# Graph layer: neighbour max pooling, normalisation and multi-head attention over adjacency

A Trainium2 kernel in raw Bass, and a series of changes to it. Each change is traced through the code, then its result is given.

The kernel handles 8192 nodes as 64 tiles of 128 rows. The scalar engine casts each adjacency tile to bf16, and the vector engine turns it into a list of up to 64 neighbour numbers plus a count; every eight tiles form a window that the tensor engine sorts by count with one-hot matmuls into `records`. For each sorted tile the vector engine copies a record into one of four `stage` buffers, Pool gathers neighbour rows by indirect DMA, the other engines take the maximum, normalise and project, and Pool scatters rows to `attn_table`. A `verdict` then picks a sparse softmax-attention pass over the same lists, or a dense pass over all nodes when a list does not represent its adjacency row. Named semaphores order the engines and DMAs, and `stepper` makes the vector engine wait on its own instructions.

## The inputs

The reference program's inputs, by name, type and shape:

~~~text
x: float32 [8192, 128]
adj: int32 [8192, 8192]
L1_gnn_W: float32 [128, 128]
L1_gnn_a: float32 [1, 4, 64]
~~~

## The kernel

This version passes the check below.

~~~python
from contextlib import ExitStack
import concourse.bass as bass
import concourse.mybir as mybir
NODES = 8192
FEAT = 128
HEADS = 4
HDIM = FEAT // HEADS
ROWS = 128
TILES = NODES // ROWS
CHUNK = 128
CHUNKS = NODES // CHUNK
SLOTS = 64
ROUNDS = SLOTS // 8
GROW = FEAT + HEADS
WINDOW = 8
PLACES = WINDOW * ROWS
LEAD = WINDOW + 2
COUNT, NODE, NODE1 = SLOTS, SLOTS + 1, SLOTS + 2
RECORD = SLOTS + 3
LEVELS = [*range(26, 46), 48, 52, 56, 60, 64]
DIGIT = 128
BLOCK = SLOTS
BLOCKS = NODES // BLOCK
EPS = 1e-5
SLOPE = 0.2
MASKED = 9.0e15
PAD_SCORE = -1.0e17
ALL = 16
def gnn_program(nc, x, adj, weight, attn, out):
    f32, bf16, i32, u32 = mybir.dt.float32, mybir.dt.bfloat16, mybir.dt.int32, mybir.dt.uint32
    ALU, ACT, AX = mybir.AluOpType, mybir.ActivationFunctionType, mybir.AxisListType
    node_table = nc.dram_tensor("node_table", (NODES + 1, FEAT), f32).ap()
    attn_table = nc.dram_tensor("attn_table", (NODES + 1, GROW), f32).ap()
    mid = nc.dram_tensor("mid", (NODES, FEAT), f32).ap()
    ctx = ExitStack()
    with ctx:
        def sb(name, shape, dt=f32):
            return ctx.enter_context(nc.sbuf_tensor(name, shape, dt))
        def ps(name, shape):
            return ctx.enter_context(nc.psum_tensor(name, shape, f32))
        def sem(name):
            return ctx.enter_context(nc.semaphore(name))
        adj_in = [sb(f"adj_in{b}", [ROWS, NODES], i32) for b in range(2)]
        keys = sb("keys", [ROWS, NODES], bf16)
        gath = [sb(f"gath{b}", [ROWS, SLOTS, GROW]) for b in range(2)]
        records = sb("records", [ROWS, TILES, RECORD], u32)
        stage = [sb(f"stage{s}", [ROWS, RECORD], u32) for s in range(4)]
        built = sb("built", [ROWS, WINDOW, RECORD])
        node_number = sb("node_number", [ROWS, TILES, 2])
        tie = sb("tie", [ROWS, WINDOW])
        sort_key = sb("sort_key", [ROWS, WINDOW])
        int_space = [sb(f"int_space{d}", [ROWS, max(CHUNKS * 8, WINDOW * RECORD)], u32) for d in range(2)]
        built_int, digit_int = (v[:, 0:WINDOW * RECORD].rearrange("p (k r) -> p k r", r=RECORD) for v in int_space)
        cand, cand_base = (v[:, 0:CHUNKS * 8].bitcast(f32).rearrange("p (c k) -> p c k", k=8) for v in int_space)
        digits = [sb(f"digits{d}", [ROWS, WINDOW, RECORD], bf16) for d in range(2)]
        place = sb("place", [ROWS, WINDOW])
        place_number = sb("place_number", [ROWS, PLACES], mybir.dt.int16)
        onehot = sb("onehot", [ROWS, WINDOW, PLACES], bf16)
        key_diag = onehot[:, 0:2, :].rearrange("p k n -> p (k n)").bitcast(f32).rearrange("p (k r) -> p k r", r=ROWS)
        column_number = sb("column_number", [ROWS, CHUNK], bf16)
        chunk_base = sb("chunk_base", [ROWS, CHUNKS])
        is_nb = sb("is_nb", [ROWS, SLOTS])
        square_sum = sb("square_sum", [ROWS, TILES])
        listed = sb("listed", [ROWS, TILES])
        x_t = [sb(f"x_t{b}", [ROWS, FEAT]) for b in range(2)]
        mid_t = [sb(f"mid_t{b}", [ROWS, FEAT]) for b in range(2)]
        row_t = [sb(f"row_t{b}", [ROWS, GROW]) for b in range(2)]
        src_score = sb("src_score", [ROWS, TILES, HEADS])
        nb_max = sb("nb_max", [ROWS, FEAT])
        bn = sb("bn", [ROWS, 6])
        mean_var = sb("mean_var", [ROWS, 2])
        std = sb("std", [ROWS, 1])
        rstd = sb("rstd", [ROWS, 1])
        shift = sb("shift", [ROWS, 1])
        normed = sb("normed", [ROWS, FEAT])
        normed_T = sb("normed_T", [FEAT, ROWS])
        stat = sb("stat", [ROWS, TILES])
        stat_r = sb("stat_r", [ROWS, TILES])
        eps_t = sb("eps_t", [ROWS, 1])
        quarter = sb("quarter", [ROWS, 1])
        ones = sb("ones", [ROWS, ROWS])
        ident = sb("ident", [ROWS, ROWS])
        w_cat = sb("w_cat", [FEAT, FEAT + 2 * HEADS])
        w_T = sb("w_T", [FEAT, FEAT])
        a_blocks = sb("a_blocks", [FEAT, 2 * HEADS])
        pad_row = sb("pad_row", [1, GROW])
        score = sb("score", [ROWS, HEADS, SLOTS])
        prob = sb("prob", [ROWS, HEADS, SLOTS])
        peak = sb("peak", [ROWS, HEADS])
        total = sb("total", [ROWS, HEADS])
        agg = sb("agg", [ROWS, FEAT])
        neg = sb("neg", [ROWS, FEAT])
        neg_exp = sb("neg_exp", [ROWS, FEAT])
        pos = sb("pos", [ROWS, FEAT])
        out_t = [sb(f"out_t{b}", [ROWS, FEAT]) for b in range(2)]
        bad = sb("bad", [ROWS, TILES])
        empty = sb("empty", [ROWS, TILES])
        bad_row = sb("bad_row", [ROWS, 1])
        bad_count = sb("bad_count", [1, 1], i32)
        peak_new = sb("peak_new", [ROWS, HEADS])
        rescale = sb("rescale", [ROWS, HEADS])
        part = sb("part", [ROWS, FEAT])
        part_sum = sb("part_sum", [ROWS, HEADS])
        p_keys = ps("p_keys", [ROWS, PLACES])
        p_sorted = ps("p_sorted", [ROWS, WINDOW, ROWS])
        p_T = ps("p_T", [FEAT, ROWS])
        p_row = ps("p_row", [ROWS, FEAT + 2 * HEADS])
        p_w = ps("p_w", [FEAT, FEAT])
        p_small = ps("p_small", [FEAT, 2 * HEADS + 1])
        p_a = p_small[:, 0:2 * HEADS]
        p_bad = p_small[0:1, 2 * HEADS:]
        weights_loaded = sem("weights_loaded")
        a_zeroed = sem("a_zeroed")
        a_loaded = sem("a_loaded")
        all_x_loaded = sem("all_x_loaded")
        const_made = sem("const_made")
        pad_made = sem("pad_made")
        setup = sem("setup")
        var_made = sem("var_made")
        std_made = sem("std_made")
        nodes_normed = sem("nodes_normed")
        nodes_relued = sem("nodes_relued")
        nodes_stored = sem("nodes_stored")
        wT_done = sem("wT_done")
        wT_copied = sem("wT_copied")
        wa_done = sem("wa_done")
        w_ready = sem("w_ready")
        adj_loaded = [sem(f"adj_loaded{b}") for b in range(2)]
        cast_done = sem("cast_done")
        squares_done = sem("squares_done")
        keys_used = sem("keys_used")
        build_step = sem("build_step")
        diag_made = sem("diag_made")
        keys_spread = sem("keys_spread")
        onehots_made = sem("onehots_made")
        sorted_done = sem("sorted_done")
        records_made = sem("records_made")
        list_ready = sem("list_ready")
        dve_holds = sem("dve_holds")
        gathered = [sem(f"gathered{b}") for b in range(2)]
        buffers_free = sem("buffers_free")
        max_made = sem("max_made")
        pool_holds = sem("pool_holds")
        post_step = sem("post_step")
        tile_var = sem("tile_var")
        tile_std = sem("tile_std")
        shift_made = sem("shift_made")
        mid_made = sem("mid_made")
        tile_normed = sem("tile_normed")
        transposed = sem("transposed")
        T_copied = sem("T_copied")
        projected = sem("projected")
        row_made = sem("row_made")
        scattered = [sem(f"scattered{b}") for b in range(2)]
        mid_stored = [sem(f"mid_stored{b}") for b in range(2)]
        check_step = sem("check_step")
        bad_row_made = sem("bad_row_made")
        bad_summed = sem("bad_summed")
        verdict = sem("verdict")
        stage_ready = sem("stage_ready")
        attn_gathered = [sem(f"attn_gathered{b}") for b in range(2)]
        attn_buffers_free = sem("attn_buffers_free")
        agg_made = sem("agg_made")
        out_ready = sem("out_ready")
        attn_step = sem("attn_step")
        score_made = sem("score_made")
        prob_made = sem("prob_made")
        neg_made = sem("neg_made")
        neg_exped = sem("neg_exped")
        mid_loaded = [sem(f"mid_loaded{b}") for b in range(2)]
        out_made = sem("out_made")
        dense_out_stored = sem("dense_out_stored")
        dense_x_loaded = sem("dense_x_loaded")
        dense_row_stored = sem("dense_row_stored")
        dense_adj_loaded = sem("dense_adj_loaded")
        dense_mask_free = sem("dense_mask_free")
        dense_loaded = [sem(f"dense_loaded{b}") for b in range(2)]
        dense_free = sem("dense_free")
        dense_step = sem("dense_step")
        dense_score = sem("dense_score")
        dense_exp = sem("dense_exp")
        block = ctx.enter_context(nc.Block())
        adj_rows = adj.rearrange("(t p) n -> t p n", p=ROWS)
        x_rows = x.rearrange("(t p) f -> t p f", p=ROWS)
        mid_rows = mid.rearrange("(t p) f -> t p f", p=ROWS)
        out_rows = out.rearrange("(t p) f -> t p f", p=ROWS)
        attn_rows = attn_table[1:NODES + 1, :].rearrange("(t p) f -> t p f", p=ROWS)
        node_blocks = node_table[1:NODES + 1, :].rearrange("(c k) f -> c k f", k=BLOCK)
        attn_blocks = attn_table[1:NODES + 1, :].rearrange("(c k) f -> c k f", k=BLOCK)
        all_x = gath[0][:, 0:TILES, 0:FEAT]
        all_sq = gath[1][:, 0:TILES, 0:FEAT]
        class Tile:
            def __init__(self, v, j):
                self.v, self.j = v, j
                self.number = WINDOW * v + j
                self.half = (WINDOW // 2) * v + j // 2
                self.b, self.s, self.k = j % 2, j % 4, j % WINDOW
                self.window = v + j // WINDOW
            def plus(self, d):
                return Tile(self.v, self.j + d)
        def tile_of(rows, t):
            return rows[bass.ds(t, 1), :, :].rearrange("o p f -> (o p) f")
        def column(tensor, t):
            return tensor[:, bass.ds(t, 1), :].rearrange("p o c -> p (o c)")
        def stepper(engine, semaphore):
            count = [0]
            engine.sem_clear(semaphore)
            def step(ins):
                count[0] += 1
                ins.then_inc(semaphore, 1)
                engine.wait_ge(semaphore, count[0])
            return step
        def steps(engine, body):
            for j in range(LEAD):
                body(Tile(0, j), None)
            turns = (TILES - 2 * WINDOW) // WINDOW
            with engine.Fori(0, turns) as v:
                for j in range(WINDOW):
                    body(Tile(v, j + LEAD), Tile(v, j))
            for j in range(turns * WINDOW, TILES):
                body(Tile(0, j + LEAD) if j + LEAD < TILES else None, Tile(0, j))
        def sorted_tiles(engine, body, per_turn=WINDOW):
            with engine.Fori(0, TILES // WINDOW - 1) as v:
                for j in range(WINDOW):
                    body(Tile(v, j))
            for j in range(TILES - WINDOW, TILES):
                body(Tile(0, j))
        def level_of(slot):
            return max([level for level in LEVELS if level <= slot], default=0)
        def by_level(engine, length, levels, body):
            if len(levels) == 1:
                body(levels[0])
                return
            mid_level = len(levels) // 2
            with engine.If(length <= levels[mid_level - 1]):
                by_level(engine, length, levels[:mid_level], body)
            with engine.Else():
                by_level(engine, length, levels[mid_level:], body)
        def longest(engine, s):
            return engine.value_load(stage[s][0:1, COUNT:COUNT + 1], min_val=0, max_val=SLOTS)
        @block.sync
        def _(sp):
            sp.sem_inc(squares_done, 2)
            sp.dma_start(all_x, x.rearrange("(t p) f -> p t f", p=ROWS)).then_inc(all_x_loaded, ALL)
            sp.dma_start(w_cat[:, 0:FEAT], weight).then_inc(weights_loaded, ALL)
            sp.wait_ge(a_zeroed, 1)
            for h in range(HEADS):
                for col, lo in ((h, HDIM), (HEADS + h, 0)):
                    sp.dma_start(a_blocks[h * HDIM:(h + 1) * HDIM, col:col + 1],
                                 attn[0, h, lo:lo + HDIM].unsqueeze(1)).then_inc(a_loaded, ALL)
            def load_adj(n):
                sp.wait_ge(squares_done, n.number + 1)
                sp.dma_start(adj_in[n.b][:], tile_of(adj_rows, n.number)).then_inc(adj_loaded[n.b], ALL)
            for j in range(2):
                load_adj(Tile(0, j))
            sp.wait_ge(nodes_relued, 1)
            sp.dma_start(node_table[1:NODES + 1, :].rearrange("(t p) f -> p t f", p=ROWS), all_x).then_inc(nodes_stored, ALL)
            def turn(n, q):
                if n is not None and not (isinstance(n.v, int) and n.number + 2 >= TILES):
                    load_adj(n.plus(2))
                if q is not None:
                    sp.wait_ge(mid_made, q.number + 1)
                    sp.dma_start(tile_of(mid_rows, q.number), mid_t[q.b][:]).then_inc(mid_stored[q.b], ALL)
            steps(sp, turn)
            for b in range(2):
                sp.wait_ge(mid_stored[b], ALL * (1 + TILES // 2))
            sp.wait_ge(verdict, 1)
            bad_rows = sp.value_load(bad_count[0:1, 0:1], min_val=0, max_val=ROWS)
            with sp.If(bad_rows == 0):
                sp.sem_inc(out_made, 2)
                def load_mid(q):
                    sp.wait_ge(out_made, q.number + 1)
                    sp.dma_start(mid_t[q.b][:], tile_of(mid_rows, q.number)).then_inc(mid_loaded[q.b], ALL)
                sorted_tiles(sp, load_mid)
            with sp.Else():
                def dense_blocks(t_all, rows_of, width):
                    with sp.Fori(0, BLOCKS // 2) as c2:
                        for b in range(2):
                            n = t_all * BLOCKS + 2 * c2 + b
                            sp.wait_ge(dense_free, n + 1)
                            src = rows_of[bass.ds(2 * c2 + b, 1), :, :].rearrange("o k f -> (o k) f")
                            sp.dma_start(gath[b][:, :, 0:width], src.unsqueeze(0).to_broadcast([ROWS, BLOCK, width])).then_inc(dense_loaded[b], ALL)
                for b in range(2):
                    sp.wait_ge(scattered[b], ALL * (1 + TILES // 2))
                with sp.Fori(0, TILES) as t:
                    sp.wait_ge(dense_mask_free, t + 1)
                    sp.dma_start(adj_in[0][:], tile_of(adj_rows, t)).then_inc(dense_adj_loaded, ALL)
                    sp.dma_start(x_t[0][:], tile_of(x_rows, t)).then_inc(dense_x_loaded, ALL)
                    dense_blocks(t, node_blocks, FEAT)
                    sp.wait_ge(mid_made, t + TILES + 1)
                    sp.dma_start(tile_of(mid_rows, t), mid_t[0][:]).then_inc(mid_stored[0], ALL)
                    sp.wait_ge(row_made, t + TILES + 1)
                    sp.dma_start(tile_of(attn_rows, t), row_t[0][:]).then_inc(dense_row_stored, ALL)
                sp.wait_ge(mid_stored[0], ALL * (1 + TILES // 2 + TILES))
                sp.wait_ge(dense_row_stored, ALL * (1 + TILES))
                with sp.Fori(0, TILES) as t:
                    sp.wait_ge(dense_mask_free, t + TILES + 1)
                    sp.dma_start(adj_in[0][:], tile_of(adj_rows, t)).then_inc(dense_adj_loaded, ALL)
                    sp.dma_start(mid_t[0][:], tile_of(mid_rows, t)).then_inc(mid_loaded[0], ALL)
                    dense_blocks(t + TILES, attn_blocks, GROW)
                    sp.wait_ge(out_made, t + 1)
                    sp.dma_start(tile_of(out_rows, t), out_t[0][:]).then_inc(dense_out_stored, ALL)
                sp.wait_ge(dense_out_stored, ALL * (1 + TILES))
        @block.gpsimd
        def _(pool):
            pool.memset(a_blocks[:], 0.0).then_inc(a_zeroed, 1)
            def numbers(tensor, pattern, base, step):
                pool.iota(tensor, pattern=pattern, base=base, channel_multiplier=step,
                          allow_small_or_imprecise_dtypes=True).then_inc(const_made, 1)
            numbers(column_number[:], [[1, CHUNK]], 1, 0)
            numbers(chunk_base[:], [[CHUNK, CHUNKS]], 0, 0)
            numbers(node_number[:], [[ROWS, TILES], [1, 2]], 0, 1)
            numbers(place_number[:], [[1, PLACES]], 0, 0)
            numbers(tie[:], [[ROWS, WINDOW]], 0, 1)
            pool.memset(ident[:], 0.0).then_inc(const_made, 1)
            pool.wait_ge(const_made, 6)
            pool.affine_select(out=ident[:], in_=ident[:], compare_op=ALU.not_equal, fill=1.0, base=0,
                               pattern=[[-1, ROWS]], channel_multiplier=1).then_inc(const_made, 1)
            pool.memset(eps_t[:], EPS).then_inc(const_made, 1)
            pool.memset(quarter[:], -0.25).then_inc(const_made, 1)
            pool.memset(ones[:], 1.0).then_inc(const_made, 1)
            pool.memset(pad_row[:, 0:FEAT], 0.0).then_inc(pad_made, 1)
            pool.memset(pad_row[:, FEAT:GROW], PAD_SCORE).then_inc(pad_made, 1)
            pool.wait_ge(pad_made, 2)
            pool.dma_start(node_table[0:1, :], pad_row[:, 0:FEAT]).then_inc(scattered[0], ALL)
            pool.dma_start(attn_table[0:1, :], pad_row[:, :]).then_inc(scattered[1], ALL)
            pool.wait_ge(nodes_stored, ALL)
            for b in range(2):
                pool.wait_ge(scattered[b], ALL)
            def gather_row(dst, table, s, col, done):
                pool.indirect_dma_start(dst, None, table, bass.IndirectOffsetOnAxis(ap=stage[s][:, col:col + 1], axis=0)).then_inc(done, ALL)
            def gather(table, width, q, done):
                length = longest(pool, q.s)
                def slots_from(first):
                    if first == SLOTS:
                        return
                    with pool.If(length > level_of(first)):
                        end = min(first + 8, SLOTS)
                        for k in range(first, end):
                            if level_of(k) == level_of(first):
                                gather_row(gath[q.b][:, k, 0:width], table, q.s, k, done)
                                continue
                            with pool.If(length > level_of(k)):
                                gather_row(gath[q.b][:, k, 0:width], table, q.s, k, done)
                            with pool.Else():
                                pool.nop()
                        slots_from(end)
                    with pool.Else():
                        pool.nop()
                for k in range(LEVELS[0]):
                    gather_row(gath[q.b][:, k, 0:width], table, q.s, k, done)
                slots_from(LEVELS[0])
            def gather_max(q):
                pool.wait_ge(buffers_free, q.number + 1)
                pool.sem_inc(pool_holds, 1)
                pool.wait_ge(list_ready, q.number + 1)
                pool.sem_inc(pool_holds, 1)
                gather_row(x_t[q.b][:], x, q.s, NODE, gathered[q.b])
                gather(node_table, FEAT, q, gathered[q.b])
            def scatter_row(q):
                pool.wait_ge(row_made, q.number + 1)
                pool.sem_inc(pool_holds, 1)
                pool.indirect_dma_start(attn_table, bass.IndirectOffsetOnAxis(ap=stage[q.s][:, NODE1:NODE1 + 1], axis=0),
                                        row_t[q.b][:], None).then_inc(scattered[q.b], ALL)
            def turn(q):
                if not (isinstance(q.v, int) and q.number == TILES - 1):
                    gather_max(q.plus(1))
                scatter_row(q)
            gather_max(Tile(0, 0))
            sorted_tiles(pool, turn)
            pool.wait_ge(verdict, 1)
            bad_rows = pool.value_load(bad_count[0:1, 0:1], min_val=0, max_val=ROWS)
            with pool.If(bad_rows == 0):
                for b in range(2):
                    pool.wait_ge(scattered[b], ALL * (1 + TILES // 2))
                def gather_attn(q):
                    pool.wait_ge(attn_buffers_free, q.number + 1)
                    pool.sem_inc(pool_holds, 1)
                    pool.wait_ge(stage_ready, q.number + 1)
                    pool.sem_inc(pool_holds, 1)
                    gather(attn_table, GROW, q, attn_gathered[q.b])
                def scatter_out(q):
                    pool.wait_ge(out_ready, q.number + 1)
                    pool.sem_inc(pool_holds, 1)
                    pool.indirect_dma_start(out, bass.IndirectOffsetOnAxis(ap=stage[q.s][:, NODE:NODE + 1], axis=0),
                                            out_t[q.b][:], None).then_inc(scattered[q.b], ALL)
                def attn_turn(q):
                    if not (isinstance(q.v, int) and q.number == TILES - 1):
                        gather_attn(q.plus(1))
                    scatter_out(q)
                gather_attn(Tile(0, 0))
                sorted_tiles(pool, attn_turn)
                for b in range(2):
                    pool.wait_ge(scattered[b], ALL * (1 + TILES))
            with pool.Else():
                pool.nop()
        @block.tensor
        def _(pe):
            pe.wait_ge(const_made, 10)
            pe.wait_ge(weights_loaded, ALL)
            nc.tensor.transpose(p_w[:], w_cat[:, 0:FEAT], ident[:]).then_inc(wT_done, 1)
            pe.wait_ge(wT_copied, 1)
            pe.wait_ge(a_loaded, ALL * 2 * HEADS)
            nc.tensor.matmul(p_a, w_T[:], a_blocks[:], start=True, stop=True).then_inc(wa_done, 1)
            pe.wait_ge(w_ready, 1)
            def sort_window(w):
                pe.wait_ge(diag_made, w + 1)
                diag = key_diag.rearrange("p k r -> p (k r)")
                for c in range(0, PLACES, 512):
                    last = nc.tensor.matmul(p_keys[:, c:c + 512], ones[:], diag[:, c:c + 512], start=True, stop=True)
                last.then_inc(keys_spread, 1)
                pe.wait_ge(records_made, w + 1)
                pe.wait_ge(onehots_made, w + 1)
                terms = [(k, d) for k in range(WINDOW) for d in range(2)]
                for q in range(WINDOW):
                    for k, d in terms:
                        last = nc.tensor.matmul(p_sorted[:, q, 0:RECORD], onehot[:, k, q * ROWS:(q + 1) * ROWS],
                                                digits[d][:, k, :], start=(k, d) == terms[0], stop=(k, d) == terms[-1])
                last.then_inc(sorted_done, 1)
            def project(s):
                pe.wait_ge(tile_normed, s + 1)
                nc.tensor.transpose(p_T[:], normed[:], ident[:]).then_inc(transposed, 1)
                pe.wait_ge(T_copied, s + 1)
                nc.tensor.matmul(p_row[:], normed_T[:], w_cat[:], start=True, stop=True).then_inc(projected, 1)
            def turn(n, q):
                if n is not None and n.k == WINDOW - 1:
                    sort_window(n.window)
                if q is not None:
                    project(q.number)
            steps(pe, turn)
            pe.wait_ge(bad_row_made, 1)
            nc.tensor.matmul(p_bad, bad_row[:], ones[:, 0:1], start=True, stop=True).then_inc(bad_summed, 1)
            pe.wait_ge(verdict, 1)
            bad_rows = pe.value_load(bad_count[0:1, 0:1], min_val=0, max_val=ROWS)
            with pe.If(bad_rows == 0):
                pe.nop()
            with pe.Else():
                with pe.Fori(0, TILES) as t:
                    project(t + TILES)
        @block.scalar
        def _(act):
            act.sem_inc(keys_used, 1)
            act.sem_inc(records_made, 1)
            act.wait_ge(const_made, 10)
            act.wait_ge(wT_done, 1)
            nc.scalar.activation(w_T[:], p_w[:], ACT.Copy).then_inc(wT_copied, 1)
            act.wait_ge(wa_done, 1)
            act.wait_ge(weights_loaded, ALL)
            nc.scalar.activation(w_cat[:, FEAT:], p_a, ACT.Copy).then_inc(w_ready, 1)
            act.wait_ge(var_made, 1)
            nc.scalar.activation(stat_r[:], stat[:], ACT.Sqrt, bias=eps_t[:], scale=1.0 / FEAT).then_inc(std_made, 1)
            def cast(n):
                act.wait_ge(adj_loaded[n.b], ALL * (n.half + 1))
                act.wait_ge(keys_used, n.number + 1)
                nc.scalar.activation(keys[:], adj_in[n.b][:], ACT.Copy).then_inc(cast_done, 1)
            def square(n):
                act.wait_ge(cast_done, n.number + 1)
                nc.scalar.activation(adj_in[n.b][:].bitcast(f32), adj_in[n.b][:], ACT.Square, bias=quarter[:],
                                     accum_out=square_sum[:, bass.ds(n.number, 1)]).then_inc(squares_done, 1)
            def norm_and_row(t, s, b, stored, value):
                act.wait_ge(tile_var, s + 1)
                nc.scalar.activation(std[:], mean_var[:, 1:2], ACT.Sqrt, bias=eps_t[:]).then_inc(tile_std, 1)
                act.wait_ge(shift_made, s + 1)
                nc.scalar.activation(normed[:], mid_t[b][:], ACT.Relu, bias=shift[:], scale=rstd[:]).then_inc(tile_normed, 1)
                act.wait_ge(transposed, s + 1)
                nc.scalar.activation(normed_T[:], p_T[:], ACT.Copy).then_inc(T_copied, 1)
                act.wait_ge(projected, s + 1)
                act.wait_ge(stored, value)
                nc.scalar.activation(row_t[b][:], p_row[:, 0:GROW], ACT.Copy)
                nc.scalar.activation(column(src_score, t), p_row[:, GROW:], ACT.Copy).then_inc(row_made, 1)
            cast(Tile(0, 0))
            square(Tile(0, 0))
            act.wait_ge(nodes_normed, 1)
            nc.scalar.activation(all_x, all_x, ACT.Relu).then_inc(nodes_relued, 1)
            def turn(n, q):
                more = n is not None and not (isinstance(n.v, int) and n.number + 1 >= TILES)
                if more:
                    cast(n.plus(1))
                if n is not None and n.k == WINDOW - 1:
                    act.wait_ge(sorted_done, n.window + 2)
                    nc.scalar.activation(records[:, bass.ds(n.window * WINDOW, WINDOW), :], p_sorted[:, :, 0:RECORD],
                                         ACT.Copy).then_inc(records_made, 1)
                if q is not None:
                    norm_and_row(q.number, q.number, q.b, scattered[q.b], ALL * (q.half + 1))
                if more:
                    square(n.plus(1))
            steps(act, turn)
            act.wait_ge(verdict, 1)
            bad_rows = act.value_load(bad_count[0:1, 0:1], min_val=0, max_val=ROWS)
            def elu_exp(t):
                act.wait_ge(neg_made, t + 1)
                nc.scalar.activation(neg_exp[:], neg[:], ACT.Exp).then_inc(neg_exped, 1)
            with act.If(bad_rows == 0):
                with act.Fori(0, TILES) as t:
                    act.wait_ge(score_made, t + 1)
                    nc.scalar.activation(prob[:], score[:], ACT.Exp).then_inc(prob_made, 1)
                    elu_exp(t)
            with act.Else():
                act.sem_inc(dense_row_stored, ALL)
                for b in range(2):
                    act.wait_ge(scattered[b], ALL * (1 + TILES // 2))
                with act.Fori(0, TILES) as t:
                    norm_and_row(t, t + TILES, 0, dense_row_stored, ALL * (t + 1))
                with act.Fori(0, TILES) as t:
                    with act.Fori(0, BLOCKS) as c:
                        act.wait_ge(dense_score, t * BLOCKS + c + 1)
                        nc.scalar.activation(prob[:], score[:], ACT.Exp)
                        nc.scalar.activation(rescale[:], peak[:], ACT.Exp).then_inc(dense_exp, 1)
                    elu_exp(t)
        @block.vector
        def _(dve):
            V = nc.vector
            dve.sem_inc(buffers_free, 2)
            dve.sem_inc(sorted_done, 1)
            for b in range(2):
                dve.sem_inc(mid_stored[b], ALL)
            step = stepper(dve, setup)
            step(V.memset(score[:], 0.0))
            dve.wait_ge(all_x_loaded, ALL)
            step(V.tensor_reduce(stat[:], all_x, AX.X, ALU.add))
            step(V.tensor_scalar(stat[:], stat[:], 1.0 / FEAT, None, ALU.mult))
            mean_b = stat[:].unsqueeze(2).to_broadcast([ROWS, TILES, FEAT])
            step(V.tensor_tensor(all_x, all_x, mean_b, ALU.subtract))
            step(V.tensor_tensor(all_sq, all_x, all_x, ALU.mult))
            V.tensor_reduce(stat[:], all_sq, AX.X, ALU.add).then_inc(var_made, 1)
            dve.wait_ge(std_made, 1)
            step(V.reciprocal(stat_r[:], stat_r[:]))
            rstd_b = stat_r[:].unsqueeze(2).to_broadcast([ROWS, TILES, FEAT])
            V.tensor_tensor(all_x, all_x, rstd_b, ALU.mult).then_inc(nodes_normed, 1)
            dve.wait_ge(const_made, 10)
            def build(n):
                step = stepper(dve, build_step)
                dve.wait_ge(cast_done, n.number + 1)
                by_chunk = keys[:].rearrange("p (c n) -> p c n", n=CHUNK)
                step(V.tensor_tensor(by_chunk, by_chunk,
                                     column_number[:].unsqueeze(1).to_broadcast([ROWS, CHUNKS, CHUNK]), ALU.mult))
                for c in range(CHUNKS):
                    last = V.max(cand[:, c, :], by_chunk[:, c, :])
                last.then_inc(keys_used, 1)
                dve.wait_ge(keys_used, n.number + 2)
                base_b = chunk_base[:].unsqueeze(2).to_broadcast([ROWS, CHUNKS, 8])
                step(V.scalar_tensor_tensor(cand_base, cand, 0.0, base_b, ALU.is_gt, ALU.mult))
                step(V.tensor_tensor(cand, cand, cand_base, ALU.add))
                flat = cand.rearrange("p c k -> p (c k)")
                for r in range(ROUNDS):
                    eight = built[:, n.k, 8 * r:8 * r + 8]
                    step(V.max(eight, flat))
                    if r < ROUNDS - 1:
                        step(V.match_replace(flat, eight, flat, 0.0))
                step(V.tensor_scalar(is_nb[:], built[:, n.k, 0:SLOTS], 0.0, 0.0, ALU.is_gt, ALU.add,
                                     accum_out=built[:, n.k, COUNT:COUNT + 1]))
            def rank_window(w):
                step = stepper(dve, build_step)
                first = w * WINDOW
                V.tensor_copy(listed[:, bass.ds(first, WINDOW)], built[:, :, COUNT])
                V.tensor_copy(built[:, :, NODE:NODE1 + 1], node_number[:, bass.ds(first, WINDOW), :])
                step(V.scalar_tensor_tensor(sort_key[:], built[:, :, COUNT], float(PLACES), tie[:], ALU.mult, ALU.add))
                dve.wait_ge(sorted_done, w + 1)
                V.tensor_tensor(key_diag, ident[:].unsqueeze(1).to_broadcast([ROWS, WINDOW, ROWS]),
                                sort_key[:].unsqueeze(2).to_broadcast([ROWS, WINDOW, ROWS]), ALU.mult).then_inc(diag_made, 1)
                dve.wait_ge(keys_spread, w + 1)
                for k in range(WINDOW):
                    last = V.tensor_scalar(onehot[:, k, :], p_keys[:], sort_key[:, k:k + 1], 0.0, ALU.is_gt, ALU.add,
                                           accum_out=place[:, k:k + 1])
                step(last)
                for k in range(WINDOW):
                    V.tensor_scalar(onehot[:, k, :], place_number[:], place[:, k:k + 1], None, ALU.is_equal)
                step(V.tensor_copy(built_int, built[:]))
                for d, bits in enumerate((NODES * 2 - DIGIT, DIGIT - 1)):
                    step(V.tensor_scalar(digit_int, built_int, bits, None, ALU.bitwise_and))
                    step(V.tensor_copy(digits[d][:], digit_int))
                dve.sem_inc(onehots_made, 1)
            def stage_record(q):
                dve.wait_ge(records_made, q.window + 2)
                if not (isinstance(q.v, int) and q.number < 4):
                    dve.wait_ge(scattered[q.b], ALL * q.half)
                V.tensor_copy(stage[q.s][:], column(records, q.number)).then_inc(list_ready, 1)
            def post(s, b, stored_before, step):
                dve.wait_ge(mid_stored[b], stored_before)
                V.tensor_tensor(mid_t[b][:], x_t[b][:], nb_max[:], ALU.add).then_inc(mid_made, 1)
                dve.wait_ge(mid_made, s + 1)
                step(V.bn_stats(bn[:], mid_t[b][:]))
                V.bn_aggr(mean_var[:], bn[:]).then_inc(tile_var, 1)
                dve.wait_ge(tile_std, s + 1)
                step(V.reciprocal(rstd[:], std[:]))
                V.scalar_tensor_tensor(shift[:], mean_var[:, 0:1], -1.0, rstd[:], ALU.mult, ALU.mult).then_inc(shift_made, 1)
            expected = [dve.alloc_register(f"expected{b}") for b in range(2)]
            for b in range(2):
                dve.reg_mov(expected[b], 0)
            def landed(b, done, dmas):
                dve.reg_add(expected[b], expected[b], ALL * dmas)
                dve.wait_ge(done, dve.snap(expected[b]))
                dve.sem_inc(dve_holds, 1)
            def maximum(q):
                step = stepper(dve, post_step)
                dve.wait_ge(list_ready, q.number + 1)
                dve.sem_inc(dve_holds, 1)
                length = longest(dve, q.s)
                def with_slots(slots):
                    landed(q.b, gathered[q.b], slots + 1)
                    V.tensor_reduce(nb_max[:], gath[q.b][:, 0:slots, 0:FEAT].rearrange("p k f -> p f k"),
                                    AX.X, ALU.max).then_inc(max_made, 1)
                by_level(dve, length, LEVELS, with_slots)
                dve.wait_ge(max_made, q.number + 1)
                post(q.number, q.b, ALL * (q.half + 1), step)
                dve.wait_ge(mid_made, q.number + 1)
                dve.sem_inc(buffers_free, 1)
            def turn(n, q):
                if n is not None:
                    build(n)
                    if n.k == WINDOW - 1:
                        rank_window(n.window)
                if q is None:
                    if isinstance(n.v, int) and n.number == WINDOW - 1:
                        for j in range(2):
                            stage_record(Tile(0, j))
                    return
                if not (isinstance(q.v, int) and q.number + 2 >= TILES):
                    stage_record(q.plus(2))
                maximum(q)
            steps(dve, turn)
            step = stepper(dve, check_step)
            dve.wait_ge(squares_done, TILES + 2)
            step(V.tensor_scalar(bad[:], listed[:], 0.5, NODES / 16, ALU.mult, ALU.add))
            step(V.tensor_tensor(bad[:], bad[:], square_sum[:], ALU.not_equal))
            step(V.tensor_scalar(empty[:], listed[:], 0.0, None, ALU.is_equal))
            step(V.tensor_tensor(bad[:], bad[:], empty[:], ALU.max))
            step(V.tensor_reduce(bad_row[:], bad[:], AX.X, ALU.max))
            dve.sem_inc(bad_row_made, 1)
            dve.wait_ge(bad_summed, 1)
            V.tensor_copy(bad_count[:], p_bad).then_inc(verdict, 1)
            dve.wait_ge(verdict, 1)
            bad_rows = dve.value_load(bad_count[0:1, 0:1], min_val=0, max_val=ROWS)
            def finish(t, b, step, stored, value):
                step(V.reciprocal(total[:], total[:]))
                agg_h = agg[:].rearrange("p (h d) -> p h d", h=HEADS)
                step(V.tensor_tensor(agg_h, agg_h, total[:].unsqueeze(2).to_broadcast([ROWS, HEADS, HDIM]), ALU.mult))
                V.tensor_scalar(neg[:], agg[:], 0.0, None, ALU.min).then_inc(neg_made, 1)
                step(V.scalar_tensor_tensor(pos[:], agg[:], 0.0, mid_t[b][:], ALU.max, ALU.add))
                dve.wait_ge(neg_exped, t + 1)
                dve.wait_ge(stored, value)
                return V.scalar_tensor_tensor(out_t[b][:], neg_exp[:], -1.0, pos[:], ALU.add, ALU.add)
            def scores(t, b, slots, step):
                dst = gath[b][:, 0:slots, FEAT:GROW].rearrange("p k h -> p h k")
                e = score[:, :, 0:slots]
                step(V.tensor_tensor(e, dst, column(src_score, t).unsqueeze(2).to_broadcast([ROWS, HEADS, slots]), ALU.add))
                step(V.scalar_tensor_tensor(e, e, SLOPE, e, ALU.mult, ALU.max))
            def weigh(b, slots, step, into):
                g = gath[b][:, 0:slots, 0:FEAT]
                w = prob[:, :, 0:slots].rearrange("p h k -> p k h").unsqueeze(3).to_broadcast([ROWS, slots, HEADS, HDIM])
                g_h = g.rearrange("p k (h d) -> p k h d", h=HEADS)
                step(V.tensor_tensor(g_h, g_h, w, ALU.mult))
                return V.tensor_reduce(into[:], g.rearrange("p k f -> p f k"), AX.X, ALU.add)
            with dve.If(bad_rows == 0):
                dve.sem_inc(attn_buffers_free, 2)
                for b in range(2):
                    dve.reg_mov(expected[b], 0)
                def stage_list(q):
                    dve.wait_ge(scattered[q.b], ALL * (TILES // 2 + q.half))
                    V.tensor_copy(stage[q.s][:], column(records, q.number)).then_inc(stage_ready, 1)
                def attend(q):
                    t, b = q.number, q.b
                    dve.wait_ge(stage_ready, t + 1)
                    dve.sem_inc(dve_holds, 1)
                    length = longest(dve, q.s)
                    def with_slots(slots):
                        step = stepper(dve, attn_step)
                        landed(b, attn_gathered[b], slots)
                        e = score[:, :, 0:slots]
                        scores(t, b, slots, step)
                        step(V.tensor_reduce(peak[:], e, AX.X, ALU.max))
                        V.tensor_tensor(e, e, peak[:].unsqueeze(2).to_broadcast([ROWS, HEADS, slots]), ALU.subtract).then_inc(score_made, 1)
                        dve.wait_ge(prob_made, t + 1)
                        V.tensor_reduce(total[:], prob[:, :, 0:slots], AX.X, ALU.add)
                        weigh(b, slots, step, agg).then_inc(agg_made, 1)
                    by_level(dve, length, LEVELS, with_slots)
                    dve.wait_ge(agg_made, t + 1)
                    dve.sem_inc(attn_buffers_free, 1)
                    step = stepper(dve, attn_step)
                    dve.wait_ge(mid_loaded[b], ALL * (q.half + 1))
                    finish(t, b, step, scattered[b], ALL * (1 + TILES // 2 + q.half)).then_inc(out_ready, 1)
                    dve.wait_ge(out_ready, t + 1)
                    dve.sem_inc(out_made, 1)
                for b in range(2):
                    dve.wait_ge(scattered[b], ALL * (1 + TILES // 2))
                for j in range(2):
                    stage_list(Tile(0, j))
                def attn_turn(q):
                    if not (isinstance(q.v, int) and q.number + 2 >= TILES):
                        stage_list(q.plus(2))
                    attend(q)
                sorted_tiles(dve, attn_turn)
            with dve.Else():
                mask = adj_in[0][:].bitcast(f32)
                dve.sem_inc(dense_free, 2)
                dve.sem_inc(dense_mask_free, 1)
                dve.sem_inc(dense_out_stored, ALL)
                with dve.Fori(0, TILES) as t:
                    step = stepper(dve, dense_step)
                    dve.wait_ge(dense_adj_loaded, ALL * (t + 1))
                    step(V.tensor_scalar(mask, adj_in[0][:], 0.0, None, ALU.not_equal))
                    step(V.memset(nb_max[:], 0.0))
                    with dve.Fori(0, BLOCKS // 2) as c2:
                        for b in range(2):
                            step = stepper(dve, dense_step)
                            dve.wait_ge(dense_loaded[b], ALL * (t * (BLOCKS // 2) + c2 + 1))
                            g = gath[b][:, :, 0:FEAT]
                            m = mask[:, bass.ds((2 * c2 + b) * BLOCK, BLOCK)].unsqueeze(2).to_broadcast([ROWS, BLOCK, FEAT])
                            step(V.tensor_tensor(g, g, m, ALU.mult))
                            step(V.tensor_reduce(part[:], g.rearrange("p k f -> p f k"), AX.X, ALU.max))
                            step(V.tensor_tensor(nb_max[:], nb_max[:], part[:], ALU.max))
                            dve.sem_inc(dense_free, 1)
                    step = stepper(dve, post_step)
                    dve.wait_ge(dense_x_loaded, ALL * (t + 1))
                    post(t + TILES, 0, ALL * (1 + TILES // 2 + t), step)
                    dve.sem_inc(dense_mask_free, 1)
                agg_h = agg[:].rearrange("p (h d) -> p h d", h=HEADS)
                with dve.Fori(0, TILES) as t:
                    step = stepper(dve, dense_step)
                    dve.wait_ge(dense_adj_loaded, ALL * (t + 1 + TILES))
                    step(V.tensor_scalar(mask, adj_in[0][:], 0.0, None, ALU.is_gt))
                    step(V.memset(peak_new[:], -3.0e38))
                    step(V.memset(total[:], 0.0))
                    step(V.memset(agg[:], 0.0))
                    with dve.Fori(0, BLOCKS // 2) as c2:
                        for b in range(2):
                            step = stepper(dve, dense_step)
                            n = t * BLOCKS + 2 * c2 + b
                            dve.wait_ge(dense_loaded[b], ALL * (t * (BLOCKS // 2) + c2 + 1 + TILES * (BLOCKS // 2)))
                            m1 = mask[:, bass.ds((2 * c2 + b) * BLOCK, BLOCK)]
                            scores(t, b, BLOCK, step)
                            step(V.tensor_tensor(score[:], score[:], m1.unsqueeze(1).to_broadcast([ROWS, HEADS, BLOCK]), ALU.mult))
                            step(V.tensor_scalar(is_nb[:], m1, -1.0, MASKED, ALU.add, ALU.mult))
                            step(V.tensor_tensor(score[:], score[:], is_nb[:].unsqueeze(1).to_broadcast([ROWS, HEADS, BLOCK]), ALU.add))
                            step(V.tensor_copy(peak[:], peak_new[:]))
                            step(V.tensor_reduce(part_sum[:], score[:], AX.X, ALU.max))
                            step(V.tensor_tensor(peak_new[:], peak[:], part_sum[:], ALU.max))
                            step(V.tensor_tensor(peak[:], peak[:], peak_new[:], ALU.subtract))
                            V.tensor_tensor(score[:], score[:], peak_new[:].unsqueeze(2).to_broadcast([ROWS, HEADS, BLOCK]),
                                            ALU.subtract).then_inc(dense_score, 1)
                            dve.wait_ge(dense_exp, n + 1)
                            step(V.tensor_reduce(part_sum[:], prob[:], AX.X, ALU.add))
                            step(V.tensor_tensor(total[:], total[:], rescale[:], ALU.mult))
                            step(weigh(b, BLOCK, step, part))
                            step(V.tensor_tensor(total[:], total[:], part_sum[:], ALU.add))
                            step(V.tensor_tensor(agg_h, agg_h, rescale[:].unsqueeze(2).to_broadcast([ROWS, HEADS, HDIM]), ALU.mult))
                            step(V.tensor_tensor(agg[:], agg[:], part[:], ALU.add))
                            dve.sem_inc(dense_free, 1)
                    dve.wait_ge(mid_loaded[0], ALL * (t + 1))
                    finish(t, 0, step, dense_out_stored, ALL * (t + 1)).then_inc(out_made, 1)
                    dve.wait_ge(out_made, t + 1)
                    dve.sem_inc(dense_mask_free, 1)
def kernel(x, adj, L1_gnn_W, L1_gnn_a):
    import numpy as np
    import concourse.bacc as bacc
    from concourse.bass_utils import run_bass_kernel_spmd
    arrays = {"x": np.asarray(x), "adj": np.asarray(adj), "weight": np.asarray(L1_gnn_W), "attn": np.asarray(L1_gnn_a)}
    nc = bacc.Bacc("TRN2", target_bir_lowering=False, num_devices=1)
    args = [nc.dram_tensor(n, a.shape, mybir.dt.from_np(a.dtype), kind="ExternalInput").ap() for n, a in arrays.items()]
    out = nc.dram_tensor("out", (NODES, FEAT), mybir.dt.float32, kind="ExternalOutput").ap()
    gnn_program(nc, *args, out)
    return run_bass_kernel_spmd(nc, [arrays], core_ids=[0]).results[0]["out"]
~~~

## The check

Each version is built for the chip and then run in the instruction-level simulator with its race detector on. The run must end, and the outputs must be finite and agree with the reference within bounds. A version can fail by a data race (a PSUM bank conflict among them), a semaphore race, a deadlock, NaN or inf, wrong values, a read of memory that it has not written, or a refusal by the build. The simulator fills memory that was never written with NaN and refuses most reads of bytes that still belong to an earlier tile.

## Change 1, to the kernel above

~~~diff
--- before.py
+++ after.py
@@ -593,8 +593,6 @@
                 dve.sem_inc(dve_holds, 1)
             def maximum(q):
                 step = stepper(dve, post_step)
-                dve.wait_ge(list_ready, q.number + 1)
-                dve.sem_inc(dve_holds, 1)
                 length = longest(dve, q.s)
                 def with_slots(slots):
                     landed(q.b, gathered[q.b], slots + 1)
~~~

The change removes from `maximum` the wait on `list_ready` and the `dve_holds` increment that stood before `longest` loads the slot count. Two things are to be checked: whether the `stage_record` copy into `stage[q.s]` is ordered as complete before the vector engine's load in `longest` reads it, and whether the amount `landed` expects on `gathered[q.b]` equals what `gather_max` issued for that tile.

In `turn`, `stage_record(q.plus(2))` stands before `maximum(q)`, so tile q's copy into `stage[q.s]` is issued in the turn of tile q-2. After it the same queue runs `maximum(q-2)`, where a `tensor_reduce` raises `max_made` and `dve.wait_ge(max_made, q.number + 1)` waits for it. Tiles 0 and 1 are copied when n is 7, and the `step` waits of `build` for tiles 8 and 9 follow. The Trainium skill's page "VectorE: DVE Perf Modes" says that a semaphore removes a stale same-engine read; here a wait on a vector instruction issued after the copy, in the same in-order queue, lies between copy and load. The newest copy goes to slot (q+2)%4, another buffer.

`gather_max` still waits on `list_ready` and loads the same word. It issues one row for `x_t`, 26 fixed slots, and slot k when the length exceeds `level_of(k)`. Length 30 gives 30 slots; length 47 gives 48, since 46 and 47 both test against 45. `by_level` picks the smallest level not below the length, also 30 and 48, so `landed` adds 31 × 16 or 49 × 16, equal to what was issued.

Verdict: it passes the check.

Result: the version passed the check.

## Change 2, to the kernel above

~~~diff
--- before.py
+++ after.py
@@ -49,16 +49,17 @@
         node_number = sb("node_number", [ROWS, TILES, 2])
         tie = sb("tie", [ROWS, WINDOW])
         sort_key = sb("sort_key", [ROWS, WINDOW])
-        int_space = [sb(f"int_space{d}", [ROWS, max(CHUNKS * 8, WINDOW * RECORD)], u32) for d in range(2)]
-        built_int, digit_int = (v[:, 0:WINDOW * RECORD].rearrange("p (k r) -> p k r", r=RECORD) for v in int_space)
-        cand, cand_base = (v[:, 0:CHUNKS * 8].bitcast(f32).rearrange("p (c k) -> p c k", k=8) for v in int_space)
+        key_diag = sb("key_diag", [ROWS, WINDOW, ROWS])
+        built_int = sb("built_int", [ROWS, WINDOW, RECORD], u32)
+        digit_int = sb("digit_int", [ROWS, WINDOW, RECORD], u32)
         digits = [sb(f"digits{d}", [ROWS, WINDOW, RECORD], bf16) for d in range(2)]
         place = sb("place", [ROWS, WINDOW])
-        place_number = sb("place_number", [ROWS, PLACES], mybir.dt.int16)
-        onehot = sb("onehot", [ROWS, WINDOW, PLACES], bf16)
-        key_diag = onehot[:, 0:2, :].rearrange("p k n -> p (k n)").bitcast(f32).rearrange("p (k r) -> p k r", r=ROWS)
+        place_number = sb("place_number", [ROWS, PLACES])
+        onehot = [sb(f"onehot{k}", [ROWS, PLACES], bf16) for k in range(WINDOW)]
         column_number = sb("column_number", [ROWS, CHUNK], bf16)
         chunk_base = sb("chunk_base", [ROWS, CHUNKS])
+        cand = sb("cand", [ROWS, CHUNKS, 8])
+        cand_base = sb("cand_base", [ROWS, CHUNKS, 8])
         is_nb = sb("is_nb", [ROWS, SLOTS])
         square_sum = sb("square_sum", [ROWS, TILES])
         listed = sb("listed", [ROWS, TILES])
@@ -405,7 +406,7 @@
             pe.wait_ge(w_ready, 1)
             def sort_window(w):
                 pe.wait_ge(diag_made, w + 1)
-                diag = key_diag.rearrange("p k r -> p (k r)")
+                diag = key_diag[:].rearrange("p k r -> p (k r)")
                 for c in range(0, PLACES, 512):
                     last = nc.tensor.matmul(p_keys[:, c:c + 512], ones[:], diag[:, c:c + 512], start=True, stop=True)
                 last.then_inc(keys_spread, 1)
@@ -414,7 +415,7 @@
                 terms = [(k, d) for k in range(WINDOW) for d in range(2)]
                 for q in range(WINDOW):
                     for k, d in terms:
-                        last = nc.tensor.matmul(p_sorted[:, q, 0:RECORD], onehot[:, k, q * ROWS:(q + 1) * ROWS],
+                        last = nc.tensor.matmul(p_sorted[:, q, 0:RECORD], onehot[k][:, q * ROWS:(q + 1) * ROWS],
                                                 digits[d][:, k, :], start=(k, d) == terms[0], stop=(k, d) == terms[-1])
                 last.then_inc(sorted_done, 1)
             def project(s):
@@ -539,9 +540,9 @@
                 last.then_inc(keys_used, 1)
                 dve.wait_ge(keys_used, n.number + 2)
                 base_b = chunk_base[:].unsqueeze(2).to_broadcast([ROWS, CHUNKS, 8])
-                step(V.scalar_tensor_tensor(cand_base, cand, 0.0, base_b, ALU.is_gt, ALU.mult))
-                step(V.tensor_tensor(cand, cand, cand_base, ALU.add))
-                flat = cand.rearrange("p c k -> p (c k)")
+                step(V.scalar_tensor_tensor(cand_base[:], cand[:], 0.0, base_b, ALU.is_gt, ALU.mult))
+                step(V.tensor_tensor(cand[:], cand[:], cand_base[:], ALU.add))
+                flat = cand[:].rearrange("p c k -> p (c k)")
                 for r in range(ROUNDS):
                     eight = built[:, n.k, 8 * r:8 * r + 8]
                     step(V.max(eight, flat))
@@ -555,20 +556,21 @@
                 V.tensor_copy(listed[:, bass.ds(first, WINDOW)], built[:, :, COUNT])
                 V.tensor_copy(built[:, :, NODE:NODE1 + 1], node_number[:, bass.ds(first, WINDOW), :])
                 step(V.scalar_tensor_tensor(sort_key[:], built[:, :, COUNT], float(PLACES), tie[:], ALU.mult, ALU.add))
-                dve.wait_ge(sorted_done, w + 1)
-                V.tensor_tensor(key_diag, ident[:].unsqueeze(1).to_broadcast([ROWS, WINDOW, ROWS]),
+                V.tensor_tensor(key_diag[:], ident[:].unsqueeze(1).to_broadcast([ROWS, WINDOW, ROWS]),
                                 sort_key[:].unsqueeze(2).to_broadcast([ROWS, WINDOW, ROWS]), ALU.mult).then_inc(diag_made, 1)
                 dve.wait_ge(keys_spread, w + 1)
+                dve.wait_ge(sorted_done, w + 1)
+                dve.sem_inc(dve_holds, 1)
                 for k in range(WINDOW):
-                    last = V.tensor_scalar(onehot[:, k, :], p_keys[:], sort_key[:, k:k + 1], 0.0, ALU.is_gt, ALU.add,
+                    last = V.tensor_scalar(onehot[k][:], p_keys[:], sort_key[:, k:k + 1], 0.0, ALU.is_gt, ALU.add,
                                            accum_out=place[:, k:k + 1])
                 step(last)
                 for k in range(WINDOW):
-                    V.tensor_scalar(onehot[:, k, :], place_number[:], place[:, k:k + 1], None, ALU.is_equal)
-                step(V.tensor_copy(built_int, built[:]))
+                    V.tensor_scalar(onehot[k][:], place_number[:], place[:, k:k + 1], None, ALU.is_equal)
+                step(V.tensor_copy(built_int[:], built[:]))
                 for d, bits in enumerate((NODES * 2 - DIGIT, DIGIT - 1)):
-                    step(V.tensor_scalar(digit_int, built_int, bits, None, ALU.bitwise_and))
-                    step(V.tensor_copy(digits[d][:], digit_int))
+                    step(V.tensor_scalar(digit_int[:], built_int[:], bits, None, ALU.bitwise_and))
+                    step(V.tensor_copy(digits[d][:], digit_int[:]))
                 dve.sem_inc(onehots_made, 1)
             def stage_record(q):
                 dve.wait_ge(records_made, q.window + 2)
~~~

The change gives `key_diag`, `built_int`, `digit_int`, `cand`, `cand_base` and each `onehot` slot its own buffer, makes `place_number` float32, and moves the `sorted_done` wait after `keys_spread`. Two things are to be checked: whether all SBUF tensors together fit in a partition, and whether each window's writes to `key_diag`, `onehot` and `digits` follow the previous window's matmul reads of them.

`key_diag` now takes 4,096 bytes per partition, `built_int` and `digit_int` 2,144 each, `cand` and `cand_base` 2,048 each, and `place_number` 4,096: 16,576 bytes, where two `int_space` buffers and an int16 `place_number` took 6,336. The eight `onehot` buffers keep 16,384. Added in order from `adj_in` (65,536), `keys` (16,384), `gath` (67,584) and `records` (17,152) down to `normed_T`, the tensors need 212,572 bytes, or 212,832 with each rounded up to 32.

The Trainium skill's page "SBUF — State Buffer" gives 224 KiB per partition less 16 KiB of descriptor scratch, about 208 KiB. That leaves at most about 160 bytes. The next declaration, `stat`, is 64 float32 values, 256 bytes, and does not fit; some 9 KiB more are declared after it.

The window ordering is in place. `dve.wait_ge(keys_spread, w + 1)` covers the matmuls that read `key_diag` before the next window writes it, and `onehot` and `digits` are written after `dve.wait_ge(sorted_done, w + 1)`. The allocation is refused before any engine's code is traced.

Verdict: the build refuses it.

Result: the version was refused by the build.

~~~text
AssertionError: ran out of SBUF while allocating tensor stat (dt.float32[128, 64]); need 256B, have 0B (base=229344, top=229344)
  line 763, in kernel: gnn_program(nc, *args, out)
  line 78, in gnn_program: stat = sb("stat", [ROWS, TILES])
  line 38, in sb: return ctx.enter_context(nc.sbuf_tensor(name, shape, dt))
~~~

## Change 3, to the kernel above

~~~diff
--- before.py
+++ after.py
@@ -660,8 +660,6 @@
                     V.tensor_copy(stage[q.s][:], column(records, q.number)).then_inc(stage_ready, 1)
                 def attend(q):
                     t, b = q.number, q.b
-                    dve.wait_ge(stage_ready, t + 1)
-                    dve.sem_inc(dve_holds, 1)
                     length = longest(dve, q.s)
                     def with_slots(slots):
                         step = stepper(dve, attn_step)
~~~

The change removes from `attend` the wait on `stage_ready` and the `dve_holds` increment that stood before `longest` loads the slot count. Two things are to be checked: whether the `stage_list` copies for the first tiles are ordered as complete before `longest` loads from `stage[q.s]`, and whether in later turns that load is ordered after the copy made two tiles earlier.

Before the loop, `stage_list(Tile(0, j))` issues vector copies into `stage[0]` and `stage[1]`, each ending in `.then_inc(stage_ready, 1)`. The turn of tile 0 then issues the copy for tile 2 into `stage[2]`, and `attend` goes straight to `longest`, a `value_load` of `stage[0][0:1, COUNT:COUNT+1]`. The only waits since the first copy are on `scattered`, at 512 and 528. Those count DMA increments from the first phase and say nothing about a vector copy.

The Trainium skill's page "PSUM — Partial Sum Buffer" states that a sequencer waits for prior instructions to be dispatched, not to complete. The load that picks the branch can thus read `stage[0]` while its copy is unfinished, and get the count of an earlier tile. `landed` could then expect a number of gathers that Pool did not issue.

For tile 1 and later the copy is issued before `attend` of the preceding tile. That call waits on `agg_made` and `out_ready`, both raised by vector instructions issued after the copy, so those loads are ordered. Tile 0's read of `stage[0]` is the race.

Verdict: it fails with a data race.

Result: the version failed with a data race.

~~~text
RaceCondition: Single-core race (core 0)
READ(stage0) without proper synchronization with prior op WRITE(stage0) which is DVE instruction #5975, but this READ is only synchronized with DVE instructions through #5974.
Prior Instruction I-23723 : DVE TensorCopy wait:S[scattered0]>=512 out=[dt.uint32@stage0_set:[[67, 128], [1, 67]]] in=[dt.uint32@records_set:[[4288, 128], [1, 67]]]  update:S[stage_ready]++1
Current Instruction I-23750 : DVE TensorLoad out=[R[DVE_tmp_load_stage0_23749]] in=[dt.uint32@stage0_set+64:[[67, 1], [1, 1]]] 
~~~
